# A change to a kernel

A Trainium2 kernel in raw Bass. Each change is traced through the code before it is run; then its result is given, and at the end why.

## The inputs

The reference program's inputs, by name, type and shape:

~~~text
x: float32 [2, 128, 256]
ctx_1024: float32 [2, 2048, 128]
mask_BxS2_bf1: bool [2, 2048]
L0_xattn_Wq: float32 [256, 2048]
L0_xattn_Wk: float32 [128, 1024]
L0_xattn_Wv: float32 [128, 1024]
L0_xattn_Wo: float32 [2048, 256]
L0_attn_w_qkv: float32 [256, 768]
L0_attn_w_out: float32 [256, 256]
L0_attn_q_gain: float32 [16]
L0_ffn_router_weight: float32 [8, 256]
L0_ffn_router_bias: float32 [8]
L0_ffn_gate_up_proj: float32 [8, 256, 512]
L0_ffn_gate_up_proj_bias: float32 [8, 512]
L0_ffn_down_proj: float32 [8, 256, 256]
L0_ffn_down_proj_bias: float32 [8, 256]
~~~

## The kernel

This version passes the check below. Parts that the changes do not touch are left out, as marked.

~~~python
import concourse.bass as bass
from concourse import mybir
from contextlib import ExitStack
import math
def perceiver_block(nc, x, ctx, mask, Wq, Wk, Wv, Wo, w_qkv, w_out, q_gain, router_w, router_b,
                    gate_up, gate_up_bias, down, down_bias, rope, out):
    f32, i32, f32r, bf16, u8 = mybir.dt.float32, mybir.dt.int32, mybir.dt.float32r, mybir.dt.bfloat16, mybir.dt.uint8
    ALU, ACT, AX = mybir.AluOpType, mybir.ActivationFunctionType, mybir.AxisListType
    P = 128
    B, T, D = x.shape
    KEYS, DV = ctx.shape[1], ctx.shape[2]
    DC = D // P
    H = Wq.shape[1] // P
    G = Wk.shape[1] // P
    KB = KEYS // P
    PAIRS = B * G
    SH = 16
    SD = D // SH
    E, TWO_I = gate_up.shape[0], gate_up.shape[2]
    IC = TWO_I // 2 // P
    SCALE = 1.0 / math.sqrt(P)
# ... lines 22 to 25 left out
    ALPHA, LIMIT = 1.702, 7.0
    es = ExitStack()
    with es:
# ... lines 29 to 31 left out
        def sb(name, shape, dt, over=None):
            n = size(dt)
            for s in shape[1:]:
                n *= s
            n = (n + 31) // 32 * 32
            if over is None:
                offset = at["next"]
                at["next"] += n
            else:
                offset = over["next"]
                over["next"] += n
                assert over["next"] <= over["end"], name
            return nc.alloc_sbuf_tensor_at(name, shape, dt, offset=offset)
# ... lines 45 to 58 left out
        gain_b = sb("gain_b", [P, SH], f32)
        rope_s = sb("rope_s", [P, 2, SD], f32)
        router_wT = sb("router_wT", [P, DC, E], f32)
        router_bb = sb("router_bb", [P, E], f32)
        gu_biasT = sb("gu_biasT", [P, IC, 2, E], f32)
# ... lines 64 to 98 left out
        qp = sb("qp", [P, PAIRS * 2 * P], f32, o)
# ... lines 100 to 104 left out
        wo_s = sb("wo_s", [P, H, D], f32, o)
        o = r_sm()
        wk_s = sb("wk_s", [P, G * P], f32, o)
        wv_s = sb("wv_s", [P, G * P], f32, o)
        wkT = sb("wkT", [P, G, P], f32, o)
        wvT = sb("wvT", [P, G, P], f32, o)
# ... lines 111 to 113 left out
        qT = sb("qT", [P, 2, 2 * B * T], f32, o)
        mask_u8 = sb("mask_u8", [P, B, KEYS], u8, o)
        h0 = sb("h0", [P, B, D], f32, o)
        hT0 = sb("hT0", [P, DC, B * T], f32, o)
        gu_bias = sb("gu_bias", [E, TWO_I], f32, o)
        router_s = sb("router_s", [E, D], f32, o)
        EA, DA = 3, 2
        o = r_late()
        gu_a = sb("gu_a", [P, EA, DC, TWO_I], f32, o)
        down_a = sb("down_a", [P, DA, IC, D], f32, o)
        o = r_p()
# ... lines 125 to 134 stand in the diff
        def per_row(name, shape, dt, piece, skip):
            out_ = []
            for b in range(B):
                o = r_ctx((2 * piece + b) * part + skip)
                out_.append(sb(f"{name}{b}", [P] + shape, dt, o))
                assert o["next"] <= r_ctx()["next"] + (2 * piece + b + 1) * part, name
            return out_
        qkz = per_row("qkz", [3, D], f32, 0, 0)
        qkT = per_row("qkT", [6, P], f32, 0, 3072)
        v1 = per_row("v1", [D], f32, 0, 6144)
        h1 = per_row("h1", [D], f32, 0, 7168)
        sq = per_row("sq", [2 * D], f32, 1, 0)
        res = per_row("res", [D], f32, 1, 0)
        hT1 = per_row("hT1", [DC * P], f32, 1, 2048)
        even = per_row("even", [2, SH // 2, SD], f32, 1, 3072)
        rot_a = per_row("rot_a", [2, SH // 2, SD], f32, 1, 4096)
        rot_b = per_row("rot_b", [2, SH // 2, SD], f32, 1, 5120)
# ... lines 152 to 157 stand in the diff
        hT2 = per_row("hT2", [DC, T], f32, 3, 6144)
        cmp_a = per_row("cmp_a", [E, E], f32, 3, 7168)
        cmp_b = per_row("cmp_b", [E, E], f32, 3, 7424)
        gatesT = per_row("gatesT", [P], f32, 3, 7680)
        norm_s = per_row("norm_s", [4, 2 * SH], f32, 0, 7168)
        stat_s = sb("stat_s", [P, B, 4, SH], f32)
        lg = per_row("lg", [E], f32, 1, 1024)
        top = per_row("top", [8], f32, 1, 1056)
        gap = per_row("gap", [4], f32, 1, 1088)
        rank = per_row("rank", [E], f32, 1, 1120)
        pick = per_row("pick", [2, E], f32, 1, 1152)
        gates = per_row("gates", [2, E], f32, 1, 1216)
        assert at["next"] <= nc.sbuf_usable_end, at
        ps = es.enter_context(nc.psum_tensor("ps", [P, 8 * 512], f32))
        def bank(k, n=512):
            return ps[:, 512 * k:512 * k + n]
        x_in, wk_in, ctx_in, mask_in = sem("x_in"), sem("wk_in"), [sem(f"ctx_in{b}") for b in range(B)], sem("mask_in")
        wq_in = [sem(f"wq_in{i}") for i in range(4)]
        wv_in, wo_in, small_in = sem("wv_in"), sem("wo_in"), sem("small_in")
# ... lines 177 to 184 left out
        scores_ready, scores_drained, nb_ready, exps = sem("scores_ready"), sem("scores_drained"), sem("nb_ready"), sem("exps")
        pT_ready, hi_ready, lo_ready = sem("pT_ready"), sem("hi_ready"), sem("lo_ready")
        u_ready, u_copied, proj_ready, proj_added = sem("u_ready"), sem("u_copied"), sem("proj_ready"), sem("proj_added")
# ... lines 188 to 206 left out
        def pair_loop(eng, body):
            body(0, 0)
            body(1, 1)
            with eng.Fori(1, G // 2) as two:
                body(two * 2, 2)
                body(two * 2 + 1, 3)
            for m in range(G, PAIRS + 2):
                body(m, m)
        def wait_above(eng, s, value, at_value):
            if at_value > 0:
                eng.wait_ge(s, value)
        def live(p):
            return 0 <= p < PAIRS
        def norm_count(n, b):
            return b if n == 0 else B + 2 * b + n - 1
        def norm_stats(dve, n, b, src):
# ... lines 223 to 227 left out
            dve.tensor_scalar(ln_ve[:, n, b:b + 1], ln_mv[:, n, b, 1:2], LN_EPS, None, ALU.add).then_inc(ln_var, 1)
        def norm_root(pool, n, b):
            k = norm_count(n, b)
            pool.wait_ge(ln_var, k + 1)
            pool.tensor_tensor(ln_rs[:, n, b:b + 1], ln_ve[:, n, b:b + 1], minus_half[:, 0:1], ALU.pow).then_inc(ln_rstd, 1)
        def norm_apply(dve, n, b, src, dst):
            k = norm_count(n, b)
# ... lines 235 to 270 stand in the diff
                pool.memset(qkz[b][:, :, :], 0.0).then_inc(s_("qkz_clear"), 1)
# ... lines 272 to 280 stand in the diff
                act.activation(dst, src, ACT.Copy).then_inc(s_(done), 1)
            if name == "hT1":
                copy_out("hT1_pe", hT1[b][:, :], bank(A_BANK, DC * P), "hT1_ready")
# ... lines 284 to 289 stand in the diff
                copy_out("qkTa_pe", qkT[b][:, 0:4, :], bank(A_BANK), "qkTa_ready")
            elif name == "qkTb":
                copy_out("qkTb_pe", qkT[b][:, 4:6, :], bank(B_BANK, 2 * P), "qkTb_ready")
            elif name[0] == "S":
                g = int(name[1])
                act.wait_ge(s_("self_nb"), 4 * b + g + 1)
                for n in range(4 * g, 4 * g + 4):
                    last = act.activation(sm1[b][:, n, :], sm1[b][:, n, :], ACT.Exp, bias=stat_s[:, b, 1, n:n + 1],
                                          accum_out=stat_s[:, b, 2, n:n + 1])
                last.then_inc(s_("self_exp"), 1)
            elif name in ("T0", "T2"):
# ... lines 301 to 304 left out
                act.activation(p1T[b][:, 0, :, :], bank(A_BANK), ACT.Copy).then_inc(s_("pT_act"), 1)
            elif name == "yT":
                copy_out("yT_pe", yT[b][:, :], bank(A_BANK, DC * P), "yT_ready")
            elif name == "hT2":
                copy_out("hT2_pe", hT2[b][:, :, :], bank(A_BANK, DC * P), "hT2_ready")
# ... lines 310 to 320 stand in the diff
            if b == B - 1:
                act.wait_ge(out_stored, 16 * B)
        def newton(dve, b, k):
            y, s, u = norm_s[b][:, 2, :], norm_s[b][:, 1, :], norm_s[b][:, 0, :]
            dve.wait_ge(s_("root_y"), 4 * b + k + 1)
            dve.scalar_tensor_tensor(out=u, in0=y, scalar=-0.5, in1=y, op0=ALU.mult, op1=ALU.mult).then_inc(s_("root_u"), 1)
            dve.wait_ge(s_("root_u"), 6 * b + 2 * k + 1)
            dve.tensor_tensor(u, u, s, ALU.mult).then_inc(s_("root_u"), 1)
            dve.wait_ge(s_("root_u"), 6 * b + 2 * k + 2)
            dve.scalar_tensor_tensor(out=y, in0=u, scalar=1.5, in1=y, op0=ALU.add, op1=ALU.mult).then_inc(s_("root_y"), 1)
        def dve_step(dve, name, b):
# ... lines 332 to 340 stand in the diff
                norm_apply(dve, 1, b, x1[b][:, :], h1[b][:, :])
            elif name == "qk":
                dve.wait_ge(s_("squares"), b + 1)
                dve.tensor_reduce(norm_s[b][:, 0, :], sq[b][:, :].rearrange("p (h d) -> p h d", d=SD), AX.X, ALU.add).then_inc(s_("norm_a"), 1)
                dve.wait_ge(s_("norm_a"), b + 1)
                dve.tensor_scalar(norm_s[b][:, 1, :], norm_s[b][:, 0, :], UNIT_EPS, None, ALU.add).then_inc(s_("norm_sums"), 1)
                dve.wait_ge(s_("norm_sums"), b + 1)
                dve.tensor_scalar(norm_s[b][:, 2, :].bitcast(i32), norm_s[b][:, 1, :].bitcast(i32), -0.5, ROOT_BITS,
                                  ALU.mult, ALU.add).then_inc(s_("root_y"), 1)
# ... lines 350 to 384 stand in the diff
                dve.wait_ge(s_("self_scores"), 4 * b + g + 1)
                for r in range(4):
                    n = 4 * g + r
                    last = dve.tensor_tensor_reduce(sm1[b][:, n, :], bank(A_BANK + g % 2)[:, r * P:(r + 1) * P], causal[:, :],
                                                    1.0, CAUSAL, ALU.add, ALU.max, stat_s[:, b, 0, n:n + 1])
                last.then_inc(s_("self_max"), 1)
                dve.wait_ge(s_("self_max"), 4 * b + g + 1)
                dve.tensor_scalar(stat_s[:, b, 1, 4 * g:4 * g + 4], stat_s[:, b, 0, 4 * g:4 * g + 4], -1.0, None, ALU.mult)\
                    .then_inc(s_("self_nb"), 1)
            elif name in ("T1", "T3"):
# ... lines 395 to 398 left out
                dve.tensor_copy(p1T[b][:, 1, :, :], bank(A_BANK).rearrange("p (h t) -> p h t", t=P)).then_inc(s_("pT_dve"), 1)
            elif name == "y":
# ... lines 401 to 404 left out
                y_v = bank(B_BANK, D).rearrange("p (c g r d) -> p c g r d", c=2, g=4, r=2)
                l_v = stat_s[:, b, 3, :].rearrange("p (g c r) -> p c g r", c=2, r=2)
                o_v = y1[b][:, :].rearrange("p (c g r d) -> p c g r d", c=2, g=4, r=2)
                for c in range(2):
                    for r in range(2):
                        last = dve.tensor_tensor(o_v[:, c, :, r, :], y_v[:, c, :, r, :],
                                                 l_v[:, c, :, r:r + 1].broadcast_to([P, 4, SD]), ALU.mult)
                last.then_inc(s_("y_ready"), 1)
# ... lines 413 to 418 stand in the diff
                norm_apply(dve, 2, b, x2[b][:, :], h1[b][:, :])
            elif name == "router":
                dve.wait_ge(s_("router_ready"), b + 1)
                dve.tensor_tensor(lg[b][:, :], bank(B_BANK, E), router_bb[:, :], ALU.add).then_inc(s_("lg"), 1)
                dve.wait_ge(s_("lg"), b + 1)
                dve.max(top[b][:, :], lg[b][:, :]).then_inc(s_("top"), 1)
                l_e = lg[b][:, :].unsqueeze(2).broadcast_to([P, E, E])
                l_j = lg[b][:, :].unsqueeze(1).broadcast_to([P, E, E])
                dve.tensor_tensor(cmp_a[b][:, :, :], l_j, l_e, ALU.is_gt)
                dve.tensor_tensor(cmp_b[b][:, :, :], l_j, l_e, ALU.is_equal).then_inc(s_("cmp"), 1)
                dve.wait_ge(s_("top"), b + 1)
                dve.tensor_tensor(gap[b][:, 0:1], top[b][:, 1:2], top[b][:, 0:1], ALU.subtract).then_inc(s_("gap"), 1)
            elif name == "rank":
                dve.wait_ge(s_("cmp"), b + 1)
                dve.tensor_tensor(cmp_b[b][:, :, :], cmp_b[b][:, :, :], lower[:, :, :], ALU.mult).then_inc(s_("before"), 1)
                dve.wait_ge(s_("before"), b + 1)
                dve.tensor_tensor(cmp_a[b][:, :, :], cmp_a[b][:, :, :], cmp_b[b][:, :, :], ALU.add).then_inc(s_("above"), 1)
                dve.wait_ge(s_("above"), b + 1)
                dve.tensor_reduce(rank[b][:, :], cmp_a[b][:, :, :], AX.X, ALU.add).then_inc(s_("ranked"), 1)
            elif name == "weigh":
                dve.wait_ge(s_("gap_exp"), b + 1)
                dve.tensor_scalar(gap[b][:, 2:3], gap[b][:, 1:2], 1.0, None, ALU.add).then_inc(s_("gap_one"), 1)
                dve.wait_ge(s_("ranked"), b + 1)
                dve.tensor_scalar(pick[b][:, 0, :], rank[b][:, :], 1.0, gap[b][:, 1:2], ALU.is_equal, ALU.mult).then_inc(s_("second"), 1)
                dve.wait_ge(s_("gap_one"), b + 1)
                dve.reciprocal(gap[b][:, 3:4], gap[b][:, 2:3]).then_inc(s_("gap_inv"), 1)
                dve.wait_ge(s_("second"), b + 1)
                dve.scalar_tensor_tensor(out=pick[b][:, 1, :], in0=rank[b][:, :], scalar=0.0, in1=pick[b][:, 0, :],
                                         op0=ALU.is_equal, op1=ALU.add).then_inc(s_("both"), 1)
                dve.wait_ge(s_("gap_inv"), b + 1)
                dve.wait_ge(s_("both"), b + 1)
                dve.tensor_scalar(gates[b][:, 0, :], pick[b][:, 1, :], gap[b][:, 3:4], None, ALU.mult)
                dve.tensor_scalar(gates[b][:, 1, :], pick[b][:, 1, :], gap[b][:, 3:4], 0.5, ALU.mult, ALU.mult).then_inc(s_("gates_ready"), 1)
            elif name == "gT":
                dve.wait_ge(s_("gatesT"), b + 1)
                dve.tensor_copy(gatesT[b][0:E, :], ps[0:E, 512 * A_BANK:512 * A_BANK + P]).then_inc(s_("gatesT_copied"), 1)
            elif name == "bias":
                dve.wait_ge(s_("bias_ready"), b + 1)
# ... lines 457 to 483 stand in the diff
                    if e == 0:
# ... lines 485 to 497 stand in the diff
            elif name == "qk":
                if b == 0:
                    pe.wait_ge(attn_w_in, 32)
                else:
                    pe.wait_ge(s_("res_init"), b)
                pe.wait_ge(s_("hT1_ready"), b + 1)
                for c in range(DC):
                    mm = pe.matmul(bank(B_BANK), hT1[b][:, c * P:(c + 1) * P], w_qkv_s[:, c, 0:2 * D], start=(c == 0), stop=(c == DC - 1))
                mm.then_inc(s_("qk_pe"), 1)
            elif name == "v":
                for c in range(DC):
                    mm = pe.matmul(bank(A_BANK, D), hT1[b][:, c * P:(c + 1) * P], w_qkv_s[:, c, 2 * D:3 * D], start=(c == 0), stop=(c == DC - 1))
                mm.then_inc(s_("v_pe"), 1)
            elif name in ("qkTa", "qkTb"):
                pe.wait_ge(s_("qk_final"), b + 1)
                if name == "qkTa":
                    pe.wait_ge(s_("v_ready"), b + 1)
                for n in range(4) if name == "qkTa" else range(4, 6):
                    dst = bank(A_BANK if n < 4 else B_BANK)[:, n % 4 * P:(n % 4 + 1) * P]
                    mm = pe.transpose(dst, qkz[b][:, n // DC, n % DC * P:(n % DC + 1) * P], ident[:, :])
                mm.then_inc(s_(name + "_pe"), 1)
            elif name[0] == "S":
                g = int(name[1])
                rows = slice(32 * g, 32 * g + 32)
                if g == 0:
                    pe.wait_ge(s_("qkTa_ready"), b + 1)
                    pe.wait_ge(s_("qkTb_ready"), b + 1)
# ... lines 525 to 531 left out
            elif name[0] == "T":
# ... lines 533 to 536 left out
                else:
                    pe.wait_ge(s_("pT_act") if g % 2 else s_("pT_dve"), 2 * b + (g - 1) // 2 + 1)
# ... lines 539 to 541 left out
            elif name[0] == "Y":
                g = int(name[1])
                pe.wait_ge(s_("pT_dve") if g % 2 else s_("pT_act"), 2 * b + g // 2 + 1)
# ... lines 545 to 551 left out
            elif name == "yT":
                pe.wait_ge(s_("y_ready"), b + 1)
                for c in range(DC):
                    mm = pe.transpose(bank(A_BANK)[:, c * P:(c + 1) * P], y1[b][:, c * P:(c + 1) * P], ident[:, :])
                mm.then_inc(s_("yT_pe"), 1)
            elif name == "proj":
                pe.wait_ge(s_("yT_ready"), b + 1)
                for c in range(DC):
                    mm = pe.matmul(bank(B_BANK, D), yT[b][:, c * P:(c + 1) * P], w_out_s[:, c, :], start=(c == 0), stop=(c == DC - 1))
                mm.then_inc(s_("self_proj"), 1)
            elif name == "hT2":
                pe.wait_ge(ln_out, norm_count(2, b) + 1)
                for c in range(DC):
                    mm = pe.transpose(bank(A_BANK)[:, c * P:(c + 1) * P], h1[b][:, c * P:(c + 1) * P], ident[:, :])
                mm.then_inc(s_("hT2_pe"), 1)
            elif name == "router":
                pe.wait_ge(s_("hT2_ready"), b + 1)
                for c in range(DC):
                    mm = pe.matmul(bank(B_BANK, E), hT2[b][:, c, :], router_wT[:, c, :], start=(c == 0), stop=(c == DC - 1))
                mm.then_inc(s_("router_ready"), 1)
            elif name == "gT":
                pe.wait_ge(s_("gates_ready"), b + 1)
                pe.transpose(ps[0:E, 512 * A_BANK:512 * A_BANK + P], gates[b][:, 0, :], ident[:, :]).then_inc(s_("gatesT"), 1)
            elif name == "bias":
                pe.wait_ge(s_("gatesT_copied"), b + 1)
                pe.matmul(bank(B_BANK, D), gatesT[b][0:E, :], down_b[:, :], start=True, stop=True).then_inc(s_("bias_ready"), 1)
            elif name == "expert":
                n = b
                if n < B * E:
                    row, e = n // E, n % E
                    if row == 0:
                        pe.wait_ge(gu_in[e], 16)
# ... lines 584 to 598 stand in the diff
                    o = n - 2
                    row, e = o // E, o % E
# ... lines 601 to 611 stand in the diff
        @block.sync
        def _(sp):
            sp.dma_start(xt[:, :, :], x.rearrange("b t d -> t b d")).then_inc(x_in, 16)
            sp.dma_start(wk_s[:, :], Wk).then_inc(wk_in, 16)
            ctx_v = ctx.rearrange("b (k p) d -> p b k d", p=P)
            for b in range(B):
# ... lines 618 to 638 left out
            sp.wait_ge(pT_ready, G * PAIRS)
# ... lines 640 to 645 left out
        def _(pool):
# ... lines 647 to 676 left out
            s, v = evacuated(("qp", G - 1))
            pool.wait_ge(s, v)
            split_q(0, 0, 0)
            split_q(1, 1, 1)
            with pool.Fori(1, G // 2) as two:
                split_q(two * 2, 0, 2)
                split_q(two * 2 + 1, 1, 3)
            for m in range(G, PAIRS):
# ... lines 685 to 693 stand in the diff
            for k, task in enumerate(prep):
                kind, n = task
                if k >= 8:
                    s, v = evacuated(prep[k - 8])
                    pe.wait_ge(s, v)
# ... lines 699 to 740 left out
                elif kind == "small":
                    pe.wait_ge(small_in, 16 * 6)
# ... lines 743 to 752 left out
            def body(m, a):
                par = a % 2
                for i in range(8):
                    if live(a):
# ... lines 757 to 759 left out
                        wait_above(pe, scores_drained, 8 * m + i - 1, 8 * a + i - 1)
                        dst = bank(i % 2)
# ... lines 762 to 781 left out
                    if live(a - d):
                        b = (a - d) // G
# ... lines 784 to 793 left out
                    if i == 6 and live(a - 2):
                        b = (a - 2) // G
                        pe.wait_ge(u_copied, m - 1)
                        for h in range(2):
                            w = wprime_v[:, bass.ds((m - 2 - G * b) * (2 * D) + h * D, D)]
                            mm = pe.matmul(bank(6 + a % 2)[:, h * D:(h + 1) * D], u_s[:, h * P:(h + 1) * P], w, start=True, stop=True)
                        mm.then_inc(proj_ready, 1)
# ... lines 801 to 807 stand in the diff
            act.dma_start(gu_bias[:, :], gate_up_bias).then_inc(small_in, 16)
            act.dma_start(router_s[:, :], router_w).then_inc(small_in, 16)
            act.dma_start(router_bb[:, :], router_b.partition_broadcast(P)).then_inc(small_in, 16)
            act.dma_start(gain_b[:, :], q_gain.partition_broadcast(P)).then_inc(small_in, 16)
            act.dma_start(rope_s[:, :, :], rope).then_inc(small_in, 16)
            act.dma_start(down_b[:, :], down_bias).then_inc(small_in, 16)
            for k, task in enumerate(prep):
# ... lines 815 to 817 left out
                if kind == "ctx":
                    if n % 4 == 0:
                        act.wait_ge(ctx_in[n // 4], 16)
                    act.activation(ctx_hi[:, 4 * n:4 * n + 4, :], ctx_s[:, 4 * n:4 * n + 4, :], ACT.Copy).then_inc(ctx_rounded, 1)
# ... lines 822 to 833 left out
                act.activation(o_, bk, ACT.Copy).then_inc(prep_act, 1)
            act.wait_ge(ctx_split, 8)
            def body(m, a):
                for i in range(8):
                    d = 1 if i >= 2 else 2
                    t = (i - 2) % 8
                    if live(a - d):
                        act.wait_ge(pT_ready, 8 * m + i - 9)
                        act.activation(pT_hi[:, t % 4, :], bank(4 + t % 2), ACT.Copy).then_inc(hi_ready, 1)
                    if i == 4 and live(a - 2):
                        act.wait_ge(u_ready, m - 1)
                        act.activation(u_s[:, :], bank(6 + a % 2, 2 * P), ACT.Copy).then_inc(u_copied, 1)
                    if i % 2 == 1:
                        d, h, half = (0, 0, (i - 5) // 2) if i >= 5 else (1, 1, (i - 1) // 2)
                        if live(a - d):
                            par, c = (a - d) % 2, 2 * h + half
                            act.wait_ge(nb_ready, 2 * (m - d) + h + 1)
                            act.activation(probs[:, par, h, half * 1024:(half + 1) * 1024],
                                           scores[:, h, half * 1024:(half + 1) * 1024], ACT.Exp,
                                           bias=neg_max[:, par, h:h + 1], scale=SCALE,
# ... lines 854 to 860 stand in the diff
            dve.memset(att_acc[:, :, :, :], 0.0).then_inc(acc_clear, 1)
            dve.wait_ge(x_in, 16)
            for b in range(B):
                norm_stats(dve, 0, b, xt[:, b, :])
            for b in range(B):
                norm_apply(dve, 0, b, xt[:, b, :], h0[:, b, :])
            for k, task in enumerate(prep):
# ... lines 868 to 871 left out
                if kind == "ctx":
# ... lines 873 to 877 left out
                    if n == 3:
                        dve.wait_ge(mask_in, 16)
                        dve.tensor_scalar(mask_bias[:, :, :], mask_u8[:, :, :], 1.0, MASKED, ALU.subtract, ALU.mult).then_inc(mask_ready, 1)
# ... lines 881 to 883 left out
                if kind == "small":
                    dve.tensor_copy(gu_biasT[:, :, :, :].rearrange("p a b c -> p (a b c)"), bk[:, 0:4 * E]).then_inc(acc_clear, 1)
# ... lines 886 to 891 left out
                elif kind == "qp":
                    for b in range(B):
                        last = dve.tensor_copy(qp[:, (b * G + n) * 2 * P:(b * G + n + 1) * 2 * P].rearrange("p (h t) -> p h t", h=2),
                                               bk.rearrange("p (h b t) -> p h b t", h=2, b=B)[:, :, b, :])
                    last.then_inc(prep_dve, 1)
# ... lines 897 to 903 left out
            def add_head(m, a, h):
                b, par = (a - 2) // G, a % 2
                if h == 0:
                    dve.wait_ge(proj_ready, m - 1)
                    wait_above(dve, proj_added, m - 2, a - 2)
                    dve.wait_ge(inv_ready, m - 1)
                last = dve.scalar_tensor_tensor(out=att_acc[:, b, h, :], in0=bank(6 + a % 2)[:, h * D:(h + 1) * D],
                                                scalar=head_inv[:, par, h:h + 1], in1=att_acc[:, b, h, :],
                                                op0=ALU.mult, op1=ALU.add)
                if h == 1:
                    last.then_inc(proj_added, 1)
            def body(m, a):
                for i in range(8):
# ... lines 917 to 920 left out
                    if live(a):
                        dve.wait_ge(scores_ready, 8 * m + i + 1)
                        wait_above(dve, exps, 4 * m + i // 2 - 3, 4 * a + i // 2 - 3)
                        wait_above(dve, scores_drained, 8 * m + i, 8 * a + i)
# ... lines 925 to 928 left out
                    if live(a):
                        b, h, par = a // G, i // 4, a % 2
                        keys = slice((i % 4) * 512, (i % 4 + 1) * 512)
                        dve.tensor_tensor_reduce(scores[:, h, keys], bank(i % 2), mask_bias[:, b, keys], 1.0,
                                                 row_max[:, par, i - 1:i] if i % 4 else -MASKED,
                                                 ALU.add, ALU.max, row_max[:, par, i:i + 1]).then_inc(scores_drained, 1)
                        if i % 4 == 3:
                            dve.wait_ge(scores_drained, 8 * m + i + 1)
                            dve.tensor_scalar(neg_max[:, par, h:h + 1], row_max[:, par, i:i + 1], -SCALE, None,
                                              ALU.mult).then_inc(nb_ready, 1)
                    if i == 6 and live(a - 1):
                        par = (a - 1) % 2
                        dve.wait_ge(exps, 4 * m)
                        dve.tensor_reduce(head_sum[:, par, :], row_sum[:, par, :].rearrange("p (h two) -> p h two", two=2),
                                          AX.X, ALU.add).then_inc(sums_ready, 1)
                        dve.wait_ge(sums_ready, m)
                        dve.reciprocal(head_inv[:, par, :], head_sum[:, par, :]).then_inc(inv_ready, 1)
                    if i == 7 and live(a - 2):
# ... lines 947 to 953 stand in the diff
_OUTS = [((2, 128, 256), 'float32')]
def _rope_table(tokens=128, width=16, base=10000.0):
    import numpy as _np
    half = width // 2
    freq = _np.float32(base) ** (-_np.arange(half, dtype=_np.float32) / _np.float32(half))
# ... lines 959 to 961 left out
def kernel(**inputs):
# ... lines 963 to 968 left out
    for name in _INS + ['rope']:
        a = _rope_table() if name == 'rope' else _np.ascontiguousarray(inputs[name])
# ... lines 971 to 981 left out
~~~

## The check

Each version is built for the chip and then run in the instruction-level simulator with its race detector on. The run must end, and the outputs must be finite and agree with the reference within bounds. A version can fail by a data race, a semaphore race, a deadlock, NaN or inf, wrong values, a read of memory that it has not written, or a refusal by the build. The simulator fills memory that was never written with NaN and refuses most reads of bytes that still belong to an earlier tile.

## Change 1, to the kernel above

~~~diff
--- before.py
+++ after.py
@@ -125,10 +125,11 @@
         gu_b = sb("gu_b", [P, E - EA, DC, TWO_I], f32, o)
         down_b_ = sb("down_b_", [P, E - DA, IC, D], f32, o)
         o = r_sm()
+        gate_r = sb("gate_r", [P, 2, IC * T], f32, o)
+        up_r = sb("up_r", [P, 2, IC * T], f32, o)
         gate_s = sb("gate_s", [P, 2, IC * T], f32, o)
+        up_c = sb("up_c", [P, 2, IC * T], f32, o)
         tanh_s = sb("tanh_s", [P, 2, IC * T], f32, o)
-        up_c = sb("up_c", [P, 2, IC * T], f32, o)
-        up_1 = sb("up_1", [P, 2, IC * T], f32, o)
         glu_s = sb("glu_s", [P, 2, IC * T], f32, o)
         act_s = sb("act_s", [P, 2, IC * T], f32, o)
         part = KB * P * 4
@@ -152,6 +153,7 @@
         y1 = per_row("y1", [D], f32, 1, 6144)
         yT = per_row("yT", [DC * P], f32, 1, 7168)
         sm1 = per_row("sm1", [SH, P], f32, 2, 0)
+        qk_c = per_row("qk_c", [2 * D], f32, 2, 0)[0]
         p1T = per_row("p1T", [2, 4, P], f32, 3, 0)
         x1 = per_row("x1", [D], f32, 3, 4096)
         x2 = per_row("x2", [D], f32, 3, 5120)
@@ -235,36 +237,71 @@
             dve.wait_ge(ln_rstd, k + 1)
             dve.tensor_scalar(dst, src, ln_mv[:, n, b, 0:1], ln_rs[:, n, b:b + 1], ALU.subtract, ALU.mult).then_inc(ln_out, 1)
         s_ = {name: sem(name) for name in (
-            "qkz_clear", "up_min", "up_ready", "qk_pe", "squares", "self_nb", "self_exp", "self_pT",
-            "self_y", "pT_act", "gap", "gap_exp", "gate_min", "tanh_ready", "res_added", "root_y", "root_u",
-            "att_sum", "x1_ready", "norm_a", "norm_sums", "norm_gain", "normed", "rotated", "qk_final",
-            "self_scores", "self_max", "pT_dve", "self_inv", "y_ready", "self_proj", "x2_ready",
-            "router_ready", "lg", "top", "cmp", "before", "above", "ranked", "gap_one", "second", "gap_inv",
-            "both", "gates_ready", "gatesT", "gatesT_copied", "bias_ready", "res_init", "gu_pe", "glu",
-            "down_ready", "act_ready", "hT1_pe", "hT1_ready", "v_pe", "v_ready", "qkTa_ready", "qkTb_ready",
-            "yT_pe", "yT_ready", "hT2_pe", "hT2_ready", "qkTa_pe", "qkTb_pe",)}.__getitem__
+            "root_y", "norm_gain", "qkz_clear", "qk_copied", "normed", "rotated", "qk_final", "qk_pe",
+            "squares", "self_nb", "self_exp", "self_pT", "self_y", "pT_act", "gap", "gap_exp", "gate_min",
+            "tanh_ready", "gu_pe", "act_ready", "res_added", "root_u", "att_sum", "x1_ready", "norm_a",
+            "norm_sums", "self_scores", "self_max", "pT_dve", "self_inv", "y_ready", "self_proj",
+            "x2_ready", "router_ready", "lg", "top", "cmp", "before", "above", "ranked", "gap_one",
+            "second", "gap_inv", "both", "gates_ready", "gatesT", "gatesT_copied", "bias_ready", "res_init",
+            "glu", "down_ready", "gate_raw", "up_raw", "up_clip", "hT1_pe", "hT1_ready", "v_pe", "v_ready",
+            "qkTa_ready", "qkTb_ready", "yT_pe", "yT_ready", "hT2_pe", "hT2_ready", "qkTa_pe", "qkTb_pe",)}.__getitem__
         A_BANK, B_BANK = 2, 3
+        def down_bank(n):
+            return 6 + n % 2 if n else A_BANK
         def run_steps(eng, step, steps):
             for name, n in steps:
                 step(eng, name, n)
         SELF_0 = [
-            ("x1", "dve", 0), ("h1", "dve", 1), ("hT1", "pe", 2), ("hT1", "act", 3), ("qk", "pe", 4), ("qk", "act", 5),
-            ("v", "pe", 5), ("v", "act", 6), ("qk", "dve", 7), ("inv1", "dve", 8), ("inv2", "dve", 9), ("unit", "dve", 10),
-            ("rope", "dve", 11), ("qkTa", "pe", 12), ("qkTa", "act", 13), ("qkTb", "pe", 13), ("qkTb", "act", 14),
-            ("S0", "pe", 15), ("S0", "dve", 16), ("S0", "act", 17), ("S1", "pe", 17), ("S1", "dve", 18), ("S1", "act", 19),
-            ("S2", "pe", 19), ("S2", "dve", 20), ("S2", "act", 21), ("S3", "pe", 21), ("S3", "dve", 22), ("S3", "act", 23),
-            ("T0", "pe", 23), ("T0", "act", 24), ("T1", "pe", 25), ("Y0", "pe", 26), ("T1", "dve", 26), ("T2", "pe", 27),
-            ("Y1", "pe", 28), ("T2", "act", 28), ("T3", "pe", 29), ("Y2", "pe", 30), ("T3", "dve", 30), ("Y3", "pe", 31),
-            ("y", "dve", 32), ("yT", "pe", 33), ("yT", "act", 34), ("proj", "pe", 35), ("proj", "dve", 36), ("h2", "dve", 38),
-            ("hT2", "pe", 39), ("hT2", "act", 40), ("router", "pe", 41), ("router", "dve", 42), ("rank", "act", 43),
-            ("rank", "dve", 43), ("weigh", "dve", 44), ("gT", "pe", 45), ("gT", "dve", 46), ("bias", "pe", 47), ("bias", "dve", 48)]
+            ("x1", "dve", 0), ("x1b", "dve", 1), ("stats1", "dve", 2), ("h1", "dve", 4), ("hT1", "pe", 5), ("hT1", "act", 6),
+            ("qk", "pe", 7), ("qk", "act", 8), ("v", "pe", 8), ("v", "act", 9), ("qk", "dve", 10), ("inv1", "dve", 11),
+            ("inv2", "dve", 12), ("qkTa", "pe", 16), ("qkTa", "act", 17), ("qkTb", "pe", 17), ("qkTb", "act", 18),
+            ("S0", "pe", 19), ("S0", "dve", 20), ("S0", "act", 21), ("S1", "pe", 21), ("S1", "dve", 22), ("S1", "act", 23),
+            ("S2", "pe", 23), ("S2", "dve", 24), ("S2", "act", 25), ("S3", "pe", 25), ("S3", "dve", 26), ("S3", "act", 27),
+            ("T0", "pe", 27), ("T0", "act", 28), ("T1", "pe", 29), ("Y0", "pe", 29), ("T1", "dve", 30), ("T2", "pe", 31),
+            ("Y1", "pe", 31), ("T2", "act", 32), ("T3", "pe", 33), ("Y2", "pe", 33), ("T3", "dve", 34), ("Y3", "pe", 35),
+            ("y", "dve", 36), ("yT", "pe", 37), ("yT", "act", 38), ("proj", "pe", 39), ("proj", "dve", 40),
+            ("stats2", "dve", 41), ("h2", "dve", 43), ("hT2", "pe", 44), ("hT2", "act", 45), ("router", "pe", 46),
+            ("router", "dve", 47), ("rank", "act", 48), ("rank", "dve", 48), ("weigh", "dve", 49), ("gT", "pe", 50),
+            ("gT", "dve", 51), ("bias", "pe", 51), ("bias", "dve", 52)]
+        SELF_0 += [(n, eng, 53 + 3 * n + late) for n in range(3) for eng, late in (("pe", 0), ("act", 0), ("dve", 1))]
         def beside(eng, m, i):
-            return [(name, 0) for name, e, slot in SELF_0 if e == eng and m == G + 2 + slot // 8 and i == slot % 8] \
+            return [(name, 0) if isinstance(name, str) else ("expert", name)
+                    for name, e, slot in SELF_0 if e == eng and m == G + 2 + slot // 8 and i == slot % 8] \
                 if isinstance(m, int) else []
-        TAIL = [(name, 1) if isinstance(name, str) else ("expert", name) for name in (
-            "x1", "h1", 0, "hT1", "qk", 1, "v", "inv1", "inv2", "unit", "rope", 2, "qkTa", "qkTb", "S0", 3, "S1", "S2", "S3", 4,
-            "T0", "T1", "Y0", "T2", 5, "Y1", "T3", "Y2", "Y3", 6, "y", "yT", 7, "proj", "h2", "hT2", "router", 8, "rank",
-            "weigh", "gT", 9, "bias", 10, 11, 12, 13, 14, 15, 16, 17)]
+        def run_tail(eng, step, names):
+            run_steps(eng, step, [(name, 1) if isinstance(name, str) else ("expert", name) for name in names])
+        def rotate(eng, name, b):
+            if name == "unit":
+                eng.wait_ge(s_("root_y"), 4 * (b + 1))
+                eng.wait_ge(small_in, 16 * 6)
+                eng.tensor_tensor(norm_s[b][:, 3, 0:SH], norm_s[b][:, 2, 0:SH], gain_b[:, :], ALU.mult)
+                eng.tensor_copy(norm_s[b][:, 3, SH:2 * SH], norm_s[b][:, 2, SH:2 * SH]).then_inc(s_("norm_gain"), 1)
+                eng.wait_ge(s_("norm_gain"), b + 1)
+                eng.wait_ge(s_("qkz_clear"), b + 1)
+                if b == 0:
+                    eng.wait_ge(s_("qk_copied"), 1)
+                qk_v = (bank(B_BANK) if b else qk_c[:, :]).rearrange("p (w n two d) -> p w n two d", w=2, two=2, d=SD)
+                rg_v = norm_s[b][:, 3, :].rearrange("p (w n two) -> p w n two", w=2, two=2)
+                for w in range(2):
+                    eng.tensor_tensor(even[b][:, w], qk_v[:, w, :, 0, :], rg_v[:, w, :, 0:1].broadcast_to([P, SH // 2, SD]), ALU.mult)
+                    dst = qkz[b][:, 1 + w, :].rearrange("p (n two d) -> p n two d", two=2, d=SD)
+                    last = eng.tensor_tensor(dst[:, :, 1, :], qk_v[:, w, :, 1, :], rg_v[:, w, :, 1:2].broadcast_to([P, SH // 2, SD]), ALU.mult)
+                last.then_inc(s_("normed"), 1)
+            elif name == "rope":
+                eng.wait_ge(s_("normed"), b + 1)
+                ev = even[b][:, :, :, :].rearrange("p w n d -> p (w n) d")
+                ra = rot_a[b][:, :, :, :].rearrange("p w n d -> p (w n) d")
+                rb = rot_b[b][:, :, :, :].rearrange("p w n d -> p (w n) d")
+                HD = SD // 2
+                eng.tensor_tensor(ra, ev, rope_s[:, 0:1, :].broadcast_to([P, SH, SD]), ALU.mult)
+                eng.tensor_tensor(rb[:, :, 0:HD], ev[:, :, HD:SD], rope_s[:, 1:2, 0:HD].broadcast_to([P, SH, HD]), ALU.mult)
+                eng.tensor_tensor(rb[:, :, HD:SD], ev[:, :, 0:HD], rope_s[:, 1:2, HD:SD].broadcast_to([P, SH, HD]), ALU.mult)\
+                    .then_inc(s_("rotated"), 1)
+                eng.wait_ge(s_("rotated"), b + 1)
+                for w in range(2):
+                    dst = qkz[b][:, 2 * w, :].rearrange("p (n two d) -> p n two d", two=2, d=SD)
+                    last = eng.tensor_tensor(dst[:, :, 0, :], rot_a[b][:, w], rot_b[b][:, w], ALU.add)
+                last.then_inc(s_("qk_final"), 1)
         def pool_step(pool, name, b):
             if name == "x1":
                 pool.wait_ge(proj_added, G * (b + 1))
@@ -272,9 +309,8 @@
                 norm_root(pool, 1, b)
             elif name == "proj":
                 norm_root(pool, 2, b)
-            elif name == "expert" and b < B * E:
-                pool.wait_ge(s_("up_min"), b + 1)
-                pool.tensor_scalar(up_1[:, b % 2, :], up_c[:, b % 2, :], -LIMIT, 1.0, ALU.max, ALU.add).then_inc(s_("up_ready"), 1)
+            elif name in ("unit", "rope"):
+                rotate(pool, name, b)
         def act_step(act, name, b):
             def copy_out(wait_for, dst, src, done):
                 act.wait_ge(s_(wait_for), b + 1)
@@ -284,6 +320,8 @@
             elif name == "qk":
                 act.wait_ge(s_("qk_pe"), b + 1)
                 act.activation(sq[b][:, :], bank(B_BANK), ACT.Square).then_inc(s_("squares"), 1)
+                if b == 0:
+                    act.activation(qk_c[:, :], bank(B_BANK), ACT.Copy).then_inc(s_("qk_copied"), 1)
             elif name == "v":
                 copy_out("v_pe", v1[b][:, :], bank(A_BANK, D), "v_ready")
             elif name == "qkTa":
@@ -310,11 +348,24 @@
             elif name == "rank":
                 act.wait_ge(s_("gap"), b + 1)
                 act.activation(gap[b][:, 1:2], gap[b][:, 0:1], ACT.Exp).then_inc(s_("gap_exp"), 1)
-            elif name == "expert" and b < B * E:
-                act.wait_ge(s_("gate_min"), b + 1)
-                act.activation(tanh_s[:, b % 2, :], gate_s[:, b % 2, :], ACT.Tanh, scale=ALPHA / 2).then_inc(s_("tanh_ready"), 1)
-            elif name == "expert" and b == B * E:
-                store(act, 0)
+            elif name == "expert":
+                n = b
+                if 1 <= n <= B * E:
+                    act.wait_ge(s_("gate_min"), n)
+                    act.activation(tanh_s[:, (n - 1) % 2, :], gate_s[:, (n - 1) % 2, :], ACT.Tanh, scale=ALPHA / 2)\
+                        .then_inc(s_("tanh_ready"), 1)
+                if n < B * E:
+                    k, e = n % 2, n % E
+                    act.wait_ge(s_("gu_pe"), n + 1)
+                    if n >= 2:
+                        act.wait_ge(s_("act_ready"), n - 1)
+                    for j, dst, done in ((0, gate_r, "gate_raw"), (1, up_r, "up_raw")):
+                        for ic in range(IC):
+                            last = act.activation(dst[:, k, ic * T:(ic + 1) * T], bank(k)[:, (j * IC + ic) * T:(j * IC + ic + 1) * T],
+                                                  ACT.Identity, bias=gu_biasT[:, ic, j, e:e + 1])
+                        last.then_inc(s_(done), 1)
+                if n == E + 4:
+                    store(act, 0)
         def store(act, b=B - 1):
             act.wait_ge(s_("res_added"), E * (b + 1))
             act.dma_start(out[b], res[b][:, :]).then_inc(out_stored, 16)
@@ -332,9 +383,11 @@
             if name == "x1":
                 dve.wait_ge(proj_added, G * (b + 1))
                 dve.tensor_tensor(y1[b][:, :], att_acc[:, b, 0, :], att_acc[:, b, 1, :], ALU.add).then_inc(s_("att_sum"), 1)
+            elif name == "x1b":
                 dve.wait_ge(s_("att_sum"), b + 1)
                 dve.scalar_tensor_tensor(out=x1[b][:, :], in0=y1[b][:, :], scalar=attend[:, b:b + 1], in1=xt[:, b, :],
                                          op0=ALU.mult, op1=ALU.add).then_inc(s_("x1_ready"), 1)
+            elif name == "stats1":
                 dve.wait_ge(s_("x1_ready"), b + 1)
                 norm_stats(dve, 1, b, x1[b][:, :])
             elif name == "h1":
@@ -350,35 +403,8 @@
                 newton(dve, b, 0)
             elif name in ("inv1", "inv2"):
                 newton(dve, b, int(name[3]))
-            elif name == "unit":
-                dve.wait_ge(s_("root_y"), 4 * (b + 1))
-                dve.wait_ge(small_in, 16 * 6)
-                dve.tensor_tensor(norm_s[b][:, 3, 0:SH], norm_s[b][:, 2, 0:SH], gain_b[:, :], ALU.mult)
-                dve.tensor_copy(norm_s[b][:, 3, SH:2 * SH], norm_s[b][:, 2, SH:2 * SH]).then_inc(s_("norm_gain"), 1)
-                dve.wait_ge(s_("norm_gain"), b + 1)
-                dve.wait_ge(s_("qkz_clear"), b + 1)
-                qk_v = bank(B_BANK).rearrange("p (w n two d) -> p w n two d", w=2, two=2, d=SD)
-                rg_v = norm_s[b][:, 3, :].rearrange("p (w n two) -> p w n two", w=2, two=2)
-                for w in range(2):
-                    dve.tensor_tensor(even[b][:, w], qk_v[:, w, :, 0, :], rg_v[:, w, :, 0:1].broadcast_to([P, SH // 2, SD]), ALU.mult)
-                    dst = qkz[b][:, 1 + w, :].rearrange("p (n two d) -> p n two d", two=2, d=SD)
-                    last = dve.tensor_tensor(dst[:, :, 1, :], qk_v[:, w, :, 1, :], rg_v[:, w, :, 1:2].broadcast_to([P, SH // 2, SD]), ALU.mult)
-                last.then_inc(s_("normed"), 1)
-            elif name == "rope":
-                dve.wait_ge(s_("normed"), b + 1)
-                ev = even[b][:, :, :, :].rearrange("p w n d -> p (w n) d")
-                ra = rot_a[b][:, :, :, :].rearrange("p w n d -> p (w n) d")
-                rb = rot_b[b][:, :, :, :].rearrange("p w n d -> p (w n) d")
-                HD = SD // 2
-                dve.tensor_tensor(ra, ev, rope_s[:, 0:1, :].broadcast_to([P, SH, SD]), ALU.mult)
-                dve.tensor_tensor(rb[:, :, 0:HD], ev[:, :, HD:SD], rope_s[:, 1:2, 0:HD].broadcast_to([P, SH, HD]), ALU.mult)
-                dve.tensor_tensor(rb[:, :, HD:SD], ev[:, :, 0:HD], rope_s[:, 1:2, HD:SD].broadcast_to([P, SH, HD]), ALU.mult)\
-                    .then_inc(s_("rotated"), 1)
-                dve.wait_ge(s_("rotated"), b + 1)
-                for w in range(2):
-                    dst = qkz[b][:, 2 * w, :].rearrange("p (n two d) -> p n two d", two=2, d=SD)
-                    last = dve.tensor_tensor(dst[:, :, 0, :], rot_a[b][:, w], rot_b[b][:, w], ALU.add)
-                last.then_inc(s_("qk_final"), 1)
+            elif name in ("unit", "rope"):
+                rotate(dve, name, b)
             elif name[0] == "S":
                 g = int(name[1])
                 dve.wait_ge(consts_ready, 2)
@@ -413,6 +439,7 @@
             elif name == "proj":
                 dve.wait_ge(s_("self_proj"), b + 1)
                 dve.tensor_tensor(x2[b][:, :], x1[b][:, :], bank(B_BANK, D), ALU.add).then_inc(s_("x2_ready"), 1)
+            elif name == "stats2":
                 dve.wait_ge(s_("x2_ready"), b + 1)
                 norm_stats(dve, 2, b, x2[b][:, :])
             elif name == "h2":
@@ -457,27 +484,22 @@
                 dve.tensor_tensor(res[b][:, :], bank(B_BANK, D), x2[b][:, :], ALU.add).then_inc(s_("res_init"), 1)
             elif name == "expert":
                 n = b
-                if n < B * E:
-                    k, e = n % 2, n % E
-                    dve.wait_ge(s_("gu_pe"), n + 1)
-                    for ic in range(IC):
-                        last = dve.tensor_scalar(gate_s[:, k, ic * T:(ic + 1) * T], bank(4 + k)[:, ic * T:(ic + 1) * T],
-                                                 gu_biasT[:, ic, 0, e:e + 1], LIMIT, ALU.add, ALU.min)
-                    last.then_inc(s_("gate_min"), 1)
-                    for ic in range(IC):
-                        last = dve.tensor_scalar(up_c[:, k, ic * T:(ic + 1) * T], bank(4 + k)[:, (IC + ic) * T:(IC + ic + 1) * T],
-                                                 gu_biasT[:, ic, 1, e:e + 1], LIMIT, ALU.add, ALU.min)
-                    last.then_inc(s_("up_min"), 1)
                 if 1 <= n <= B * E:
                     k = (n - 1) % 2
                     dve.wait_ge(s_("tanh_ready"), n)
                     dve.scalar_tensor_tensor(out=glu_s[:, k, :], in0=tanh_s[:, k, :], scalar=1.0, in1=gate_s[:, k, :],
                                              op0=ALU.add, op1=ALU.mult).then_inc(s_("glu"), 1)
                     dve.wait_ge(s_("glu"), n)
-                    dve.wait_ge(s_("up_ready"), n)
                     if n >= 3:
                         dve.wait_ge(s_("down_ready"), n - 2)
-                    dve.tensor_tensor(act_s[:, k, :], glu_s[:, k, :], up_1[:, k, :], ALU.mult).then_inc(s_("act_ready"), 1)
+                    dve.scalar_tensor_tensor(out=act_s[:, k, :], in0=up_c[:, k, :], scalar=1.0, in1=glu_s[:, k, :],
+                                             op0=ALU.add, op1=ALU.mult).then_inc(s_("act_ready"), 1)
+                if n < B * E:
+                    k = n % 2
+                    dve.wait_ge(s_("gate_raw"), n + 1)
+                    dve.tensor_scalar(gate_s[:, k, :], gate_r[:, k, :], LIMIT, None, ALU.min).then_inc(s_("gate_min"), 1)
+                    dve.wait_ge(s_("up_raw"), n + 1)
+                    dve.tensor_scalar(up_c[:, k, :], up_r[:, k, :], LIMIT, -LIMIT, ALU.min, ALU.max).then_inc(s_("up_clip"), 1)
                 if 2 <= n:
                     row, e = (n - 2) // E, (n - 2) % E
                     dve.wait_ge(s_("down_ready"), n - 1)
@@ -485,13 +507,14 @@
                         dve.wait_ge(s_("res_init"), row + 1)
                     else:
                         dve.wait_ge(s_("res_added"), n - 2)
-                    dve.scalar_tensor_tensor(out=res[row][:, :], in0=bank(6 + n % 2, D), scalar=gates[row][:, 1, e:e + 1],
+                    dve.scalar_tensor_tensor(out=res[row][:, :], in0=bank(down_bank(n - 2), D), scalar=gates[row][:, 1, e:e + 1],
                                              in1=res[row][:, :], op0=ALU.mult, op1=ALU.add).then_inc(s_("res_added"), 1)
         def pe_step(pe, name, b):
             if name == "hT1":
                 pe.wait_ge(ln_out, norm_count(1, b) + 1)
                 if b > 0:
                     pe.wait_ge(s_("gatesT_copied"), b)
+                    pe.wait_ge(s_("res_added"), 1)
                 for c in range(DC):
                     mm = pe.transpose(bank(A_BANK)[:, c * P:(c + 1) * P], h1[b][:, c * P:(c + 1) * P], ident[:, :])
                 mm.then_inc(s_("hT1_pe"), 1)
@@ -584,15 +607,15 @@
                     if e == 0:
                         pe.wait_ge(s_("hT2_ready"), row + 1)
                     if n == 0:
-                        pe.wait_ge(proj_added, PAIRS)
+                        pe.wait_ge(scores_drained, 8 * PAIRS)
                     if n >= 2:
-                        pe.wait_ge(s_("up_min"), n - 1)
+                        pe.wait_ge(s_("up_raw"), n - 1)
                     w = gu_a[:, e] if e < EA else gu_b[:, e - EA]
                     for j in range(2):
                         for ic in range(IC):
                             for c in range(DC):
                                 lhs = w[:, c, ic * 2 * P:(ic + 1) * 2 * P].rearrange("p (i two) -> p two i", two=2)[:, j, :]
-                                mm = pe.matmul(bank(4 + n % 2)[:, (j * IC + ic) * T:(j * IC + ic + 1) * T], lhs, hT2[row][:, c, :],
+                                mm = pe.matmul(bank(n % 2)[:, (j * IC + ic) * T:(j * IC + ic + 1) * T], lhs, hT2[row][:, c, :],
                                                start=(c == 0), stop=(c == DC - 1))
                     mm.then_inc(s_("gu_pe"), 1)
                 if n >= 2:
@@ -601,11 +624,13 @@
                     if row == 0:
                         pe.wait_ge(down_in[e], 16)
                     pe.wait_ge(s_("act_ready"), o + 1)
+                    if o == 1:
+                        pe.wait_ge(proj_added, PAIRS)
                     if o >= 2:
                         pe.wait_ge(s_("res_added"), o - 1)
                     w = down_a[:, e] if e < DA else down_b_[:, e - DA]
                     for ic in range(IC):
-                        mm = pe.matmul(bank(6 + o % 2, D), act_s[:, o % 2, ic * T:(ic + 1) * T], w[:, ic, :],
+                        mm = pe.matmul(bank(down_bank(o), D), act_s[:, o % 2, ic * T:(ic + 1) * T], w[:, ic, :],
                                        start=(ic == 0), stop=(ic == IC - 1))
                     mm.then_inc(s_("down_ready"), 1)
         block = es.enter_context(nc.Block())
@@ -685,9 +710,11 @@
                 split_q(m, m % 2, m)
                 if m == G + 3:
                     run_steps(pool, pool_step, [("x1", 0)])
-                if m == G + 6:
+                if m == G + 4:
+                    run_steps(pool, pool_step, [("unit", 0), ("rope", 0)])
+                if m == G + 7:
                     run_steps(pool, pool_step, [("proj", 0)])
-            run_steps(pool, pool_step, TAIL)
+            run_tail(pool, pool_step, ("x1", "proj"))
         @block.tensor
         def _(pe):
             pe.wait_ge(ident_ready, 1)
@@ -801,7 +828,9 @@
                     run_steps(pe, pe_step, beside('pe', m, i))
             wprime_v = wprime[:, :, :].rearrange("p h n -> p (h n)")
             pair_loop(pe, body)
-            run_steps(pe, pe_step, TAIL)
+            run_tail(pe, pe_step, (3, "hT1", "qk", "v", 4, "qkTa", "qkTb", "S0", "S1", 5, "S2", "S3", 6, "T0", "T1", "Y0",
+                                  "T2", "Y1", "T3", "Y2", "Y3", "yT", "proj", 7, "hT2", "router", 8, 9, "gT", "bias",
+                                  10, 11, 12, 13, 14, 15, 16, 17))
         @block.scalar
         def _(act):
             act.dma_start(mask_u8[:, :, :].rearrange("p b n -> p (b n)"), mask.rearrange("b n -> (b n)").partition_broadcast(P)).then_inc(mask_in, 16)
@@ -854,7 +883,8 @@
                                            accum_out=row_sum[:, par, c:c + 1]).then_inc(exps, 1)
                     run_steps(act, act_step, beside('act', m, i))
             pair_loop(act, body)
-            run_steps(act, act_step, TAIL)
+            run_tail(act, act_step, ("hT1", 3, "qk", "v", 4, "qkTa", "qkTb", "S0", 5, "S1", "S2", 6, "S3", "T0", "T2", "yT",
+                                    7, "hT2", 8, "rank", 9, 10, 11, 12, 13, 14, 15, 16, 17))
             store(act)
         @block.vector
         def _(dve):
@@ -947,7 +977,9 @@
                         add_head(m, a, 1)
                     run_steps(dve, dve_step, beside('dve', m, i))
             pair_loop(dve, body)
-            run_steps(dve, dve_step, TAIL)
+            run_tail(dve, dve_step, ("x1", "x1b", "stats1", "h1", 3, "qk", "inv1", "inv2", "unit", "rope", 4, "S0", "S1", 5,
+                                    "S2", "S3", 6, "T1", "T3", "y", "proj", "stats2", "h2", 7, "router", 8, "rank",
+                                    "weigh", 9, "gT", "bias", 10, 11, 12, 13, 14, 15, 16, 17))
 _INS = ['x', 'ctx_1024', 'mask_BxS2_bf1', 'L0_xattn_Wq', 'L0_xattn_Wk', 'L0_xattn_Wv', 'L0_xattn_Wo', 'L0_attn_w_qkv',
         'L0_attn_w_out', 'L0_attn_q_gain', 'L0_ffn_router_weight', 'L0_ffn_router_bias', 'L0_ffn_gate_up_proj',
         'L0_ffn_gate_up_proj_bias', 'L0_ffn_down_proj', 'L0_ffn_down_proj_bias']
~~~

### Trace

1. The diff in order.
- Region `r_sm`: adds `gate_r`, `up_r`, drops `up_1`, moves `up_c`.
- `qk_c` over `sm1[0]` (piece 2).
- Semaphores: adds `qk_copied`, `gate_raw`, `up_raw`, `up_clip`; drops `up_min`, `up_ready`.
- `down_bank`, new `SELF_0` slots with experts 0 to 2, `beside`, `run_tail`.
- `rotate` shared by Pool (row 0) and DVE (row 1).
- ACT: copy of qk, Identity evacuation of gate and up, store at n == E+4.
- DVE: `x1b`, `stats1`, `stats2`, clips from SBUF, the act product from `up_c`.
- PE: gate/up banks 4,5 become 0,1; down 0 goes to bank 2; new waits.
- Pool hooks at G+4 and G+7; four separate tails.

2. Sizes. The tails end at 17 = B*E+1, so B=2 and E=8. `SELF_0` formerly reached slot 48, and `m == G + 2 + slot // 8` must stay within PAIRS+1. G=8 gives PAIRS=16 and m up to 17. The last new slot is 53+6+1=60, so m=17, i=4. Every new slot is emitted. D=256, SH=16, SD=16, IC=2, and KB=16 gives part=8192.

3. `r_sm` space. Seven buffers of 2*256*4=2048 bytes make 14336. `wk_s`, `wv_s`, `wkT`, `wvT` at 4096 each already need 16384 from the same region, so the assert holds. Experts now write during m=16, 17. Is anything beneath them alive? Bytes 0 to 14336 carry the prep weights and their transposes. ACT's first `gate_r` write follows `gu_pe` 1, which PE posts after `scores_drained` 128, long after prep. For the prep weights and their transposes, closed by that chain.

4. `qk_c`: 2048 bytes at the start of `sm1[0]`. ACT writes it after `qk_pe` 1. That follows `hT1`, `ln_out`, `x1_ready` and `dve.wait_ge(proj_added, G * (b + 1))` = 8, so all row-0 cross work is over and its context part is free. DVE overwrites those bytes at S0, after `self_scores`. That needs qkTa, which waits for `qk_final` 1, posted by Pool after its reads. Ordered.

5. Pool operands in `rotate`. Would Pool read PSUM? `(bank(B_BANK) if b else qk_c[:, :])` picks SBUF for b=0, and only DVE runs b=1. The Trainium skill's PSUM page bars Pool from PSUM, and that is respected. `norm_s`, `gain_b`, `rope_s`, `even`, `rot_a`, `rot_b` and `qkz` are SBUF. `small_in` 96 covers the first-read tables, `root_y` 4 the Newton result (qk posts 1, newton 0, 1, 2 give 4), `qkz_clear` the memset.

6. Read after write on Pool: gains are read after `norm_gain`, `even` after `normed`, `ra` and `rb` after `rotated`. The skill warns that Pool cores are not mutually ordered, but every operand is elementwise on the same partitions and the waits stand between. `norm_s[0]` lies under `h1[0]`. DVE `h2` rewrites it only after `self_proj`, downstream of `qk_final`. Fine.

7. Shared semaphores: `norm_gain`, `normed`, `rotated`, `qk_final` get one increment from Pool and one from DVE. Can DVE's meet Pool's wait for 1? DVE reaches unit for row 1 only after row 0's S0 step, which needs Pool's `qk_final`. No.

8. Bank 3, row 0. Readers are the Square and Copy on ACT. PE overwrites at qkTb after `qk_final`, which follows `qk_copied`. PE `v` uses bank 2. No collision.

9. Pool hooks. At m=11, norm_root needs stats1 (slot 2, m=10) and feeds `h1` (slot 4, m=10). At m=12, unit and rope need inv2 (slot 12, m=11) and feed qkTa (slot 16, m=12, i=0). Does the later `split_q(13)` block? PE needs pair 13 only at m=13. At m=15, norm_root needs stats2 (slot 41, m=15, i=1) and feeds h2 (slot 43). `split_q(15)` precedes it. The internals of split_q are left out; with alternating slots it depends on pair m-2. No cycle in the printed lines.

10. Experts in the loop. PE expert 0 is slot 53 (m=16, i=5) and waits for `scores_drained` 128, posted by m=15, i=7. Banks 0 and 1 are then free. ACT 0 posts gate_raw and up_raw 1, and DVE 0 (slot 54) posts gate_min 1. PE and ACT 1 are slot 56, DVE 1 slot 57 posts act_ready 1. PE 2 (slot 59) needs up_raw 1 and act_ready 1, writes down 0 to bank 2 and posts down_ready 1; DVE 2 (slot 60) reads it. The loads for gu_in[0..2] and down_in[0] are left out, so their place cannot be checked.

11. Bank 2 for down 0: gT's data was read before `gatesT_copied` 1, which PE awaited at bias. Row 1's hT1 has `pe.wait_ge(s_("res_added"), 1)`. Down 1 uses bank 7 after `proj_added` 16, and down 2 uses bank 6 after it in PE order. Down 3 reuses 7 after res_added 2. DVE reads `down_bank(n - 2)`, the same map.

12. Does anyone wait for `up_clip`? Nobody. `act_s` for expert n-1 reads `up_c[k]`, written in step n-1. Between them DVE issues glu and waits `s_("glu"), n`. The skill describes the VectorE queue as strict FIFO, and glu is behind the clip, so its completion follows the clip's. The kernel relies on the same completion order for `cmp_a`. No stale read.

13. Slot reuse, n=5. ACT writes `gate_r[1]` after act_ready 4, issued by DVE in step 4 behind both clips of expert 3. `tanh_s[0]` (expert 4) follows gate_min 5, issued after glu of expert 2. PE bank 1 for n=5 follows up_raw 4. `act_s` for expert 4 at n=5 follows down_ready 3, and o=2 was its former slot user. `gate_s[1]` is rewritten after the glu of expert 3. All safe.

14. `gu_biasT` is now read by ACT, while DVE wrote it in prep. DVE's scores_drained 128, then PE's gu_pe, order it. Identity takes a [P,1] bias, PSUM in, SBUF out; legal. Indexing `[:, ic, j, e:e+1]` matches the earlier j=0 gate, j=1 up.

15. Tail, start. PE 3 needs act_ready 2, posted in loop step 2. ACT 3 needs gate_min 3 and gu_pe 4. DVE 3 needs tanh 3, gate_raw 4, down_ready 2. PE 4 needs act_ready 3, and ACT 4 gate_min 4, both from DVE 3 before its row-1 qk. DVE then runs unit and rope, so qkTa proceeds.

16. Middle. ACT 5 follows S0 and needs gu_pe 6 from PE 5, behind S1, which does not need DVE 5. ACT 6 before S3 needs gu_pe 7, posted after PE S3, whose bank was drained by DVE S1. DVE 7 follows h2. ACT 7 follows yT, PE 7 follows proj. DVE 8 precedes rank, and ACT 8 precedes its rank exp. PE 9 needs act_ready 8, then gT needs gates_ready 2 from weigh, before DVE 9. No cycle.

17. End. res_init 2 precedes DVE 10 (o=8). Store 0 at ACT 12 needs res_added 8, from DVE 9. At n=16 ACT posts tanh 16; at n=17 only down 15 and its addition remain, giving res_added 16 for the final store.

18. Values: min(LIMIT) then max(-LIMIT), then +1 times glu, equals the former result. The gate clip is unchanged.

19. Nothing printed fails. The riskiest access is the unsignalled-looking `up_c` read, closed by `dve.wait_ge(s_("glu"), n)`; next is expert 0's reuse of score banks, closed by `pe.wait_ge(scores_drained, 8 * PAIRS)`. The residual risk is in the left-out load order and split_q. The forecast is a pass.

Verdict before the run: it passes the check (chance of passing: 83 in 100).

### Result

The version passed the check.

## Why change 1 passed

A near version deadlocked:

~~~text
DeadlockException: Deadlock detected!
simulate(): machine quiescent with 18 timeline(s) still parked — deadlock:
  core 0 I-1540: parked on SemWait { wait: SyncWait { sync_type: semaphore, id: 165, ant_name: Some("qk_final"), wait_mode: sem_ge_imm, wait_value: Some(1), wait_reg: None }, receive_overhead_ns: 12 }
  core 0 I-191: parked on SemWait { wait: SyncWait { sync_type: semaphore, id: 151, ant_name: Some("pT_ready"), wait_mode: sem_ge_imm, wait_value: Some(128), wait_reg: None }, receive_overhead_ns: 0 }
[cut]
~~~

From that version to this one:

~~~diff
--- before.py
+++ after.py
@@ -154,4 +154,5 @@
         yT = per_row("yT", [DC * P], f32, 1, 7168)
         sm1 = per_row("sm1", [SH, P], f32, 2, 0)
+        qk_c = per_row("qk_c", [2 * D], f32, 2, 0)[0]
         p1T = per_row("p1T", [2, 4, P], f32, 3, 0)
         x1 = per_row("x1", [D], f32, 3, 4096)
@@ -237,6 +238,6 @@
             dve.tensor_scalar(dst, src, ln_mv[:, n, b, 0:1], ln_rs[:, n, b:b + 1], ALU.subtract, ALU.mult).then_inc(ln_out, 1)
         s_ = {name: sem(name) for name in (
-            "root_y", "norm_gain", "qkz_clear", "normed", "rotated", "qk_final", "qk_pe", "squares",
-            "self_nb", "self_exp", "self_pT", "self_y", "pT_act", "gap", "gap_exp", "gate_min",
+            "root_y", "norm_gain", "qkz_clear", "qk_copied", "normed", "rotated", "qk_final", "qk_pe",
+            "squares", "self_nb", "self_exp", "self_pT", "self_y", "pT_act", "gap", "gap_exp", "gate_min",
             "tanh_ready", "gu_pe", "act_ready", "res_added", "root_u", "att_sum", "x1_ready", "norm_a",
             "norm_sums", "self_scores", "self_max", "pT_dve", "self_inv", "y_ready", "self_proj",
@@ -278,5 +279,7 @@
                 eng.wait_ge(s_("norm_gain"), b + 1)
                 eng.wait_ge(s_("qkz_clear"), b + 1)
-                qk_v = bank(B_BANK).rearrange("p (w n two d) -> p w n two d", w=2, two=2, d=SD)
+                if b == 0:
+                    eng.wait_ge(s_("qk_copied"), 1)
+                qk_v = (bank(B_BANK) if b else qk_c[:, :]).rearrange("p (w n two d) -> p w n two d", w=2, two=2, d=SD)
                 rg_v = norm_s[b][:, 3, :].rearrange("p (w n two) -> p w n two", w=2, two=2)
                 for w in range(2):
@@ -318,4 +321,6 @@
                 act.wait_ge(s_("qk_pe"), b + 1)
                 act.activation(sq[b][:, :], bank(B_BANK), ACT.Square).then_inc(s_("squares"), 1)
+                if b == 0:
+                    act.activation(qk_c[:, :], bank(B_BANK), ACT.Copy).then_inc(s_("qk_copied"), 1)
             elif name == "v":
                 copy_out("v_pe", v1[b][:, :], bank(A_BANK, D), "v_ready")
@@ -706,4 +711,6 @@
                 if m == G + 3:
                     run_steps(pool, pool_step, [("x1", 0)])
+                if m == G + 4:
+                    run_steps(pool, pool_step, [("unit", 0), ("rope", 0)])
                 if m == G + 7:
                     run_steps(pool, pool_step, [("proj", 0)])
~~~

Row 0's `unit` and `rope` are absent from the new `SELF_0`, so neither DVE nor any other engine reaches them through `beside`. Their only issuer is Pool's hook under `if m == G + 4:`, `run_steps(pool, pool_step, [("unit", 0), ("rope", 0)])`. That line is where the change could most easily break, and the near version lacks it.

Without it, `rotate` never runs for b=0. The row-1 call sits in DVE's tail, behind the loop, so `qk_final` stays at 0. The message shows a wait for `qk_final` >= 1, likely PE's `pe.wait_ge(s_("qk_final"), b + 1)` in `qkTa` at slot 16, m=12. PE stops there and pair work ends early. The second wait, `pT_ready` >= 128, is likely sync's `sp.wait_ge(pT_ready, G * PAIRS)`, a consequence. The deciding rule comes from the code and the message: a wait needs an issued increment.

The hook is legal only because ACT copies bank 3 into `qk_c` and posts `qk_copied`, and `rotate` reads `qk_c` for b=0. The Trainium skill's PSUM page says GpSimd cannot access PSUM. No run in which Pool reads the bank directly is shown. The copy lands in `sm1[0]` bytes, which DVE rewrites only after scores that depend on `qk_final`.

On a chip. No chip run of this version is shown, and a pass in the simulator leaves that open.

The trace in hindsight. The forecast was right. Step 9 decided it: it placed Pool's `unit` and `rope` at m=12, after `inv2` at m=11 and before `qkTa` needs them. Steps 4 and 5 closed the copy's lifetime and the PSUM ban. The counts hold when redone: G=8 agrees with 2*G*G=128 in the message, and slot 60 falls at m=17, i=4. Steps 9 and 10 rested on left-out lines, `split_q` and the expert loads, and step 4 assumed the context layout. The pass settles these doubts for the simulator only.

To carry over. When steps move from one engine's schedule to another's, check for each row that some engine still issues the step that posts each awaited semaphore. When the new engine is Pool, also check that every operand has been moved out of PSUM.
